# Neighbour maximum followed by three graph attention layers over 8192 nodes

A Trainium2 kernel in raw Bass, and a series of changes to it. Each change is traced through the code, then its result is given.

The first part takes, for every node, the feature maximum over its neighbours: 64 row tiles of `adj` are turned on the tensor engine, counted into `tally` in PSUM, and converted by the vector engine into row indices `idx` with up to 24 slots per node. The Pool queue gathers those rows from `x_ext`, which holds `x` and a row of `-BIG` for empty slots, while a second path selects rows by matmul into `sums` and folds them into `top` with `pair`, 32 pairs to a quad of 512 columns. `first_norm` then adds `x` and computes the statistics, and `attention_layer` is written for three layers over 16 column chunks. Every engine has its own instruction stream, and counted semaphores such as `sums_ready`, `sums_used`, `cnt_used` and `low_in` order the buffers that engines share within a part.

## The inputs

The reference program's inputs, by name, type and shape:

~~~text
x: float32 [8192, 128]
adj: int32 [8192, 8192]
L1_gnn_W: float32 [128, 128]
L1_gnn_a: float32 [256, 1]
L2_gnn_W: float32 [128, 128]
L2_gnn_a: float32 [256, 1]
L3_gnn_W: float32 [128, 128]
L3_gnn_a: float32 [256]
~~~

## The kernel

This version passes the check below. Parts that the changes do not touch are left out, as marked.

~~~python
from contextlib import ExitStack
import concourse.bass as bass
from concourse import mybir
F32 = mybir.dt.float32
BF16 = mybir.dt.bfloat16
FP8 = mybir.dt.float8e4
I32 = mybir.dt.int32
U32 = mybir.dt.uint32
U8 = mybir.dt.uint8
U16 = mybir.dt.uint16
ALU = mybir.AluOpType
ACT = mybir.ActivationFunctionType
AXX = mybir.AxisListType.X
P = 128
N = 8192
F = 128
T = N // P
WORD = 16
WPG = P // WORD
COLS = 2 * WPG
NW = N // WORD
EXPONENT = 0x7F800000
MORE = 8
DEEP = 4
SLOTS = 24
SIZES = (12, 3, 2, 2, 5)
GROUPS = len(SIZES)
FIRST = [sum(SIZES[:g]) for g in range(GROUPS)]
SURE = 2
HALF = SLOTS // 2
LATER = 2
SRT = (SLOTS + 7) // 8 * 8
CI = 512
NC = N // CI
TC = CI // P
STORE_AT = (0, 1, 3, 5)
STORES = TC * len(STORE_AT)
TRB = 8
PIECES = 4
PW = N // PIECES
HT = PW // P // TRB
COUNT_AT = {2: (0, 1), 3: (2,), 4: (3,), 5: (4,), 6: (5,), 7: (6, 7)}
BIG = 3.0e38
EPS = 1e-5
THR = 1e-4
TINY = 1e-30
QJ = T // 4
SPREAD_AT = 51
THETA_AT = 56
RATIO_AT = 8
CHAIN = 2
LN_EXP = "natural_log_exp_and_others"
STEPS_SET = "sigmoid_and_others"
WR = 8
AR = 4
AHEAD_AT = 1
LAG = 4
STEEP = 2.0 ** 30
EXPO_AT = 50
XW_AT = 36
NORM = 8
BEHIND = 4
GXP = 8
def hold(eng, sem, value):
    eng.wait_ge(sem, value)
    if not isinstance(value, int):
        eng.sem_inc(SPARE[0], 1)
SPARE = []
SEMS = []
class Phase:
# ... lines 71 to 75 left out
    def take(self, name):
        self.all.append(self.nc.alloc_semaphore(name=name))
        return self.all[-1]
# ... lines 79 to 82 left out
class Steps:
    def __init__(self, eng, sem, base=0):
        self.eng, self.sem, self.base, self.n = eng, sem, base, 0
    def did(self, ins):
        self.n += 1
        ins.then_inc(self.sem, 1)
    def settle(self):
        if self.base + self.n > 0:
            self.eng.wait_ge(self.sem, self.base + self.n)
    def do(self, ins):
        self.did(ins)
        self.settle()
class Tally:
    def __init__(self, eng, sem, start=0):
        self.eng, self.sem, self.n = eng, sem, 0
        self.reg = eng.alloc_register(f"tally_{sem.name}")
        eng.reg_mov(self.reg, start)
    def wait(self, n=1):
        self.eng.reg_add(self.reg, self.reg, n)
        hold(self.eng, self.sem, self.reg)
    def did(self, ins):
        self.n += 1
        ins.then_inc(self.sem, 1)
    def settle(self):
        n, self.n = self.n, 0
        self.wait(n)
    def do(self, ins):
        self.did(ins)
        self.settle()
def neighbour_max(nc, x, adj, mask_t, x_ext, nm, deg, consts):
    ident_b, ident, powers, code_no, firsts, found, due = consts
    with ExitStack() as ctx:
        sb = lambda n, s, d: ctx.enter_context(nc.sbuf_tensor(n, s, d))
        sem = SEMS[0]
        adjb = sb("adjb", [P, PIECES, PW], I32)
        stage = sb("stage", [P, 2, T, CI], FP8)
        lone = sb("lone", [P, 2, 2, CI], FP8)
# ... lines 120 to 139 left out
        ones = sb("ones", [P, 1], BF16)
        tp = [ctx.enter_context(nc.psum_tensor(f"tp{i}", [P, TRB, P], BF16)) for i in range(2)]
        tally = ctx.enter_context(nc.psum_tensor("tally", [P, T, COLS], F32))
        first_ps = ctx.enter_context(nc.psum_tensor("first_ps", [P, 2, CI], F32))
        sums = ctx.enter_context(nc.psum_tensor("sums", [P, 2, CI], F32))
        cnt, code_ps, before = tally[:, :, COLS - 1], tally[:, :, 0:WPG], tally[:, :, WPG:COLS - 1]
        turned_ps = tp[1][:, :, :].rearrange("p a b -> p (a b)").bitcast(F32)
        need_ps = tp[1][0:1, 0, 0:8].bitcast(F32)
        high = keys[:, 0:NW]
        low_half = adjb[:, :, :].bitcast(BF16).rearrange("p h (n two) -> p h n two", two=2)[:, :, :, 0]
        x_in = sem("x_in")
        x_copied = sem("x_copied")
        split = sem("split")
# ... lines 153 to 190 left out
        FJ = 32
# ... lines 192 to 195 left out
        def _(sp):
            sp.dma_start(nm[:, :, :], x.rearrange("(t p) f -> p t f", p=P)).then_inc(x_in, 16)
            for h in range(PIECES):
                sp.dma_start(adjb[:, h, :], adj[0:P, h * PW:(h + 1) * PW]).then_inc(adj_in[h], 16)
            with sp.Fori(1, T) as t:
                for h in range(PIECES):
                    hold(sp, transposed, (t - 1) * 8 + (h + 1) * HT)
                    sp.dma_start(adjb[:, h, :], adj[bass.ds(t * P, P), h * PW:(h + 1) * PW]).then_inc(adj_in[h], 16)
            sp.wait_ge(flag_ready, 1)
            more = sp.value_load(flag[0:1, 0:1], min_val=0, max_val=1)
            with sp.If(more != 0):
                with sp.Fori(0, T) as t:
                    hold(sp, fb_adj_used, t + 1)
                    sp.dma_start(fb_rows, adj[bass.ds(t * P, P), :]).then_inc(fb_adj, 16)
                    with sp.Fori(0, N // FJ) as s:
                        hold(sp, fb_step, (t * (N // FJ) + s) * 3 + 1)
                        sp.dma_start(
                            xb, x[bass.ds(s * FJ, FJ), :].rearrange("j f -> (j f)").partition_broadcast(P),
                        ).then_inc(fb_x, 16)
        @block.gpsimd
        def _(pool):
            pool.dma_start(x_ext[0:N, :], x).then_inc(x_copied, 16)
            pool.wait_ge(low_ready, 1)
            pool.dma_start(x_ext[N:N + 1, :], top[0:1, 0, 0:F]).then_inc(low_in, 16)
            pool.wait_ge(x_copied, 16)
            pool.wait_ge(low_in, 16)
            blanks = Tally(pool, blanked, 1)
            extra = Tally(pool, low_in, 16)
            pool.sem_inc(blanked, 1)
            for free in (upper_free, lower_free, rest_free):
                pool.sem_inc(free, 1)
            def gather(k, first, number, done):
                for s in range(first, first + number):
                    pool.indirect_dma_start(ring[:, s, :], None, x_ext,
                                            bass.IndirectOffsetOnAxis(ap=idx[:, k, s:s + 1], axis=0)).then_inc(done, 16)
            def report():
                extra.wait(0)
                blanks.wait(0)
                pool.sem_inc(rest_ready, 1)
            def tile(t, k, paced=True):
                def follow(part):
                    if paced:
# ... lines 238 to 274 left out
            def phase(t, q, k, turn=True, needs=True, pairs=None, quad=None):
                for e in range(8):
                    if turn:
                        if k == 0 and e == 0:
                            if quad > 0:
                                act.wait_ge(stage_out[q], quad * STORES * 16)
                        hold(act, transposed, t * 8 + e + 1)
                        nc.scalar.activation(stage[:, q, e * TRB:(e + 1) * TRB, k * P:(k + 1) * P],
                                             tp[e % 2][:, :, :].bitcast(U16), ACT.Sign, saturate=False).then_inc(evacuated, 1)
                    if e == 0 and needs:
                        hold(act, need_summed, t - 1)
                        nc.scalar.activation(need_i[0:1, k % 2, :], need_ps, ACT.Copy).then_inc(need_in, 1)
                    if pairs is not None and e + 1 in pairs[1]:
                        lone_pair(pairs[0] + e + 1, (e + 1) % 2)
                    if e in STORE_AT and t >= TC:
                        store(t // TC - 1, k * len(STORE_AT) + STORE_AT.index(e))
# ... lines 291 to 309 left out
        def _(pe):
            pe.wait_ge(split, 5)
            def turn(t, e):
# ... lines 313 to 318 left out
                last.then_inc(transposed, 1)
            def rows_in_need(s, k, turns):
                hold(pe, evacuated, (s + 2) * 8 + 2 if turns else T * 8 + 2)
                hold(pe, need_made, s + 1)
                nc.tensor.matmul(need_ps, ones[:, :], need[:, k % 2, :], start=True, stop=True).then_inc(need_summed, 1)
            def count(q, k, e):
                for g in range(e * TRB, (e + 1) * TRB):
                    last = nc.tensor.matmul(tally[:, g, :], stage[:, q, g, k * P:(k + 1) * P], powers[:, :], start=True, stop=True)
                return last
            def firsts_of(p, q, n):
                hold(pe, lone_made, p)
                for a in range(2):
                    last = nc.tensor.matmul(first_ps[:, a, :], firsts[:, :], stage[:, q, 2 * n + a, :], start=True, stop=True)
                last.then_inc(first_made, 1)
            def sum_pair(p, b, n):
                hold(pe, lone_made, p + 1)
                hold(pe, sums_used, p + 1)
                for a in range(2):
                    for part_ in range(3):
                        last = nc.tensor.matmul(sums[:, a, :], xs[:, part_, 2 * n + a, :], lone[:, b, a, :], start=(part_ == 0), stop=(part_ == 2))
                last.then_inc(sums_ready, 1)
            def turn_top(quad):
                hold(pe, top_merged, quad + 1)
                for k in range(TC):
                    last = nc.tensor.transpose(turned_ps[:, k * P:(k + 1) * P], merged[:, k * P:(k + 1) * P], ident[:, :])
                last.then_inc(top_turned, 1)
            def phase(t, q, k, turns=True, needs=True, quad=None, tops=True):
                for e in range(8):
                    if turns:
                        if e == 1 and needs:
                            hold(pe, need_in, t - 1)
                        if e == 1 and k == 0 and quad is not None and tops:
                            hold(pe, top_used, quad)
                        turn(t, e)
                    if e == 0 and needs:
                        rows_in_need(t - 2, k, turns)
                    n = 8 * k + e
                    if quad is not None:
                        p = quad * 32 + n
                        if k == 0 and e == 0 and tops:
                            firsts_of(p + 1, 1 - q, n + 1)
                            sum_pair(p, n % 2, n)
                            hold(pe, evacuated, t * 8 + 2 if turns else T * 8 + 2)
                            if needs:
                                hold(pe, need_in, t - 1)
                            turn_top(quad - 1)
                        else:
                            if n + 1 < 32:
                                firsts_of(p + 1, 1 - q, n + 1)
                            elif turns:
                                firsts_of(p + 1, q, 0)
                            sum_pair(p, n % 2, n)
                    elif k == TC - 1 and e == 7:
                        hold(pe, evacuated, t * 8 + 8 + 2)
                        for a in range(2):
                            last = nc.tensor.matmul(first_ps[:, a, :], firsts[:, :], stage[:, q, a, :], start=True, stop=True)
                        last.then_inc(first_made, 1)
                    if turns and e >= 2:
                        if e == 2:
                            hold(pe, cnt_used, t + 1)
                        hold(pe, evacuated, t * 8 + COUNT_AT[e][-1] + 1 + 2)
                        for block_ in COUNT_AT[e]:
                            last = count(q, k, block_)
                        if e == 7:
                            last.then_inc(counted, 1)
# ... lines 384 to 395 left out
        def _(dve):
            dve.sem_inc(sums_used, 1)
            dve.sem_inc(cnt_used, 1)
            steps = Steps(dve, dve_step)
            side = Steps(dve, side_step)
            tree = Steps(dve, ring_step)
            nc.vector.memset(top[0:1, 0, 0:F], -BIG).then_inc(low_ready, 1)
            steps.do(nc.vector.memset(ones[:, :], 1.0))
            steps.do(nc.vector.memset(need[:, :, :], 0.0))
            dve.wait_ge(x_in, 16)
            for k in range(3):
                nc.vector.tensor_copy(xs[:, k, :, :], nm[:, :, :]).then_inc(split, 1)
                dve.wait_ge(split, 2 * k + 1)
                if k < 2:
                    nc.vector.tensor_tensor(out=nm[:, :, :], in0=nm[:, :, :], in1=xs[:, k, :, :], op=ALU.subtract).then_inc(split, 1)
                    dve.wait_ge(split, 2 * k + 2)
            dve.wait_ge(low_in, 16)
            def pair(p, n):
                hold(dve, sums_ready, p + 1)
                if n == 0:
                    nc.vector.tensor_copy(top[:, :, :], sums[:, :, :]).then_inc(sums_used, 1)
                else:
                    nc.vector.tensor_tensor(out=top[:, :, :], in0=top[:, :, :], in1=sums[:, :, :], op=ALU.max).then_inc(sums_used, 1)
            def larger(to, first, second, number):
                tree.settle()
                return nc.vector.tensor_tensor(out=ring[:, to:to + number, :], in0=ring[:, first:first + number, :],
                                               in1=ring[:, second:second + number, :], op=ALU.max)
            def into(s, first, second):
                tree.settle()
                one = lambda i: nm[:, bass.ds(s, 1), :] if i is None else ring[:, i:i + 1, :]
                return nc.vector.tensor_tensor(out=nm[:, bass.ds(s, 1), :], in0=one(first), in1=one(second), op=ALU.max)
            def merge(quad):
                hold(dve, sums_used, (quad + 1) * (T // 2) + 1)
                nc.vector.tensor_tensor(out=merged[:, :], in0=top[:, 0, :], in1=top[:, 1, :], op=ALU.max).then_inc(top_merged, 1)
            def take_top(quad):
                hold(dve, top_turned, quad + 1)
                tiles = nm[:, bass.ds(quad * TC, TC), :].rearrange("p k f -> p (k f)")
                nc.vector.tensor_tensor(out=tiles, in0=tiles, in1=turned_ps, op=ALU.max).then_inc(top_used, 1)
            def phase(t, k, extracts=True, finishes=True, quad=None, tops=True):
                s = t - 1
                old = t - 3
                h = HALF
                tops = tops and quad is not None and k == 0
                def bits(ap):
                    return ap.bitcast(I32)
                def step(e):
                    if quad is not None:
                        pair(quad * 32 + 8 * k + e, 8 * k + e)
                x, y = codes[:, :], many[:, :]
                by_group = lambda ap: ap.rearrange("p (g w) -> p g w", w=WPG)
                if tops:
                    merge(quad - 1)
                if finishes:
                    hold(dve, gathered, (old + 1) * 16 * SIZES[0])
# ... lines 450 to 473 left out
                if extracts:
                    steps.settle()
                    side.settle()
                    nc.vector.tensor_tensor(out=by_group(x), in0=code_ps, in1=by_group(high), op=ALU.subtract).then_inc(cnt_used, 1)
                if finishes:
                    into(old, 0, 2).then_inc(lower_free, 1)
# ... lines 480 to 533 left out
                if extracts:
# ... lines 535 to 538 left out
                    steps.settle()
                    steps.did(nc.vector.tensor_tensor(out=base[:, :], in0=base[:, :], in1=bit[:, :], op=ALU.add))
                    nc.vector.tensor_copy(need[:, (k + 1) % 2, 0:GROUPS - SURE], pad[:, FIRST[SURE]:FIRST[-1] + 1:SIZES[SURE]]).then_inc(need_made, 1)
                    side.did(nc.vector.tensor_reduce(found[:, bass.ds(s, 1)], pad[:, 0:SLOTS], axis=AXX, op=ALU.add))
                    steps.settle()
                    side.settle()
                    steps.do(nc.vector.scalar_tensor_tensor(out=pad[:, :], in0=base[:, :], scalar=-127.0 - N, in1=pad[:, :], op0=ALU.add, op1=ALU.mult))
                    nc.vector.tensor_scalar(idx[:, (k + 1) % 2, :], pad[:, :], float(N), None, ALU.add).then_inc(idx_ready, 1)
            for t in range(1, TC):
                phase(t, t, finishes=t >= 3)
            for k in range(TC):
                phase(TC + k, k, quad=0, tops=False)
            for quad in range(2, NC):
                for k in range(TC):
# ... lines 553 to 565 left out
            steps.do(nc.vector.tensor_tensor(out=due[:, :], in0=due[:, :], in1=lowest[:, :], op=ALU.max))
            nc.vector.tensor_reduce(missed[:, :], due[:, :], axis=AXX, op=ALU.max).then_inc(missed_ready, 1)
            dve.wait_ge(missed_shared, 1)
            nc.vector.tensor_copy(flag[:, :], missed_all[:, :]).then_inc(flag_ready, 1)
# ... lines 570 to 573 left out
            with dve.If(more != 0):
# ... lines 575 to 577 left out
                with dve.Fori(0, T) as t:
                    hold(dve, fb_adj, (t + 1) * 16)
                    nc.vector.tensor_scalar(lim, fb_rows, 0.0, 2.0, ALU.not_equal, ALU.mult).then_inc(nm_done, 1)
                    hold(dve, nm_done, t * 3 + 1)
                    nc.vector.tensor_scalar(lim, lim, -1.0, BIG, ALU.add, ALU.mult).then_inc(nm_done, 1)
                    nc.vector.memset(ring[:, 0, :], -BIG).then_inc(nm_done, 1)
                    hold(dve, nm_done, t * 3 + 3)
# ... lines 585 to 597 left out
def first_norm(nc, x, X, deg, has, stats):
    with ExitStack() as ctx:
        sem = SEMS[0]
        bn = ctx.enter_context(nc.sbuf_tensor("bn0", [P, T, 6], F32))
        xin = ctx.enter_context(nc.sbuf_tensor("xin", [P, T, F], F32))
        x_in, step, bn_done, ag_done = sem("x_again"), sem("step0"), sem("bn_done"), sem("ag_done")
        block = ctx.enter_context(nc.Block())
        @block.sync
        def _(sp):
            sp.dma_start(xin[:, :, :], x.rearrange("(t p) f -> p t f", p=P)).then_inc(x_in, 16)
        @block.vector
        def _(dve):
            s = Steps(dve, step)
            s.do(nc.vector.tensor_scalar(has[:, :], deg[:, :], 1.0, None, ALU.min))
            s.do(nc.vector.tensor_tensor(out=X[:, :, :], in0=X[:, :, :], in1=has[:, :].unsqueeze(2).to_broadcast([P, T, F]), op=ALU.mult))
            dve.wait_ge(x_in, 16)
            s.do(nc.vector.tensor_tensor(out=X[:, :, :], in0=X[:, :, :], in1=xin[:, :, :], op=ALU.add))
            for t in range(T):
                nc.vector.bn_stats(bn[:, t, :], X[:, t, :]).then_inc(bn_done, 1)
            dve.wait_ge(bn_done, T)
            for t in range(T):
                nc.vector.bn_aggr(stats[:, t, :], bn[:, t, :]).then_inc(ag_done, 1)
            dve.wait_ge(ag_done, T)
def attention_layer(nc, layer, W, a_src, a_dst, mask_t, X, has, stats, rstd, ident, lastrow, nhd, dest, out=None):
    cut, fresh = layer == 1, layer <= 2
    with ExitStack() as ctx:
        sb = lambda n, s, d: ctx.enter_context(nc.sbuf_tensor(f"{n}_{layer}", s, d))
        names = [0]
        def sem(n):
            names[0] += 1
            return SEMS[0](f"{n}_{layer}")
        XT = sb("XT", [P, N], F32)
        GX = sb("GX", [P, T, F], F32)
        Wn = sb("Wn", [P, F], F32)
        WT = sb("WT", [P, F], F32)
        Wa = None if cut else sb("Wa", [P, F + 1], F32)
        A3 = sb("A3", [P, 3], F32)
        U3 = sb("U3", [P, 3], F32)
        Urep = sb("Urep", [P, P], F32)
        sdh = sb("sdh", [P, T, 3], F32)
        dm = sb("dm", [P, 2], F32)
        D = sb("D", [P, 2], F32)
        nb = sb("nb", [P, 3], F32)
        E = sb("E", [P, T], F32)
        G = sb("G", [P, T], F32)
        zc = sb("zc", [P, 1], F32)
        mrow = sb("mrow", [1, F + 1], F32)
        cm = None if cut else sb("cm", [P, P], F32)
        if cut:
            steep = sb("steep", [P, 1], F32)
            offset = sb("offset", [P, T], F32)
            lift = sb("lift", [P, P], BF16)
            three = sb("three", [P, P], BF16)
            ident16 = sb("ident16", [P, P], BF16)
            zcol = sb("zcol", [P, T], F32)
            qcol = sb("qcol", [P, T], F32)
            qz = sb("qz", [P, T + TC, 2], F32)
            colparts = sb("colparts", [P, T + TC, 3], BF16)
        bn = sb("bn", [P, TC, 6], F32)
        mv = sb("mv", [P, TC, 2], F32)
        rs = sb("rs", [P, TC], F32)
        epsc = sb("epsc", [P, 1], F32)
        banks = [ctx.enter_context(nc.psum_tensor(f"bank{i}_{layer}", [P, 512], F32)) for i in range(8)]
        m = sb("m", [P, 2, T, CI], FP8)
        mask_in = [[sem(f"mask_in{b}{k}") for k in range(4)] for b in range(2)]
        def load_mask(sp, c, b, k):
            src = mask_t[bass.ds(c, 1), :, :].rearrange("c p (t n) -> p (c t) n", n=CI)
            sp.dma_start(m[:, b, k * QJ:(k + 1) * QJ, :].bitcast(U8), src[:, k * QJ:(k + 1) * QJ, :]).then_inc(mask_in[b][k], 16)
        with ExitStack() as pctx:
            psem = lambda n: SEMS[0](f"{n}_{layer}")
            if cut:
                B = pctx.enter_context(nc.sbuf_tensor("B_1", [P, T], F32))
                low = pctx.enter_context(nc.sbuf_tensor("low_1", [P, 1], F32))
                rest = pctx.enter_context(nc.sbuf_tensor("rest_1", [P, T], F32))
            w_in, step, eps_made, rstd_made = psem("w_in"), psem("prep_step"), psem("eps_made"), psem("rstd_made")
            x_ready, tr, ev = psem("x_ready"), psem("tr"), psem("ev")
            wt_ps, wt_sb, u_ps, u_sb = psem("wt_ps"), psem("wt_sb"), psem("u_ps"), psem("u_sb")
            cm_sb, wa_ps = psem("cm_sb"), psem("wa_ps")
# ... lines 676 to 678 left out
            NG = T // 4
            @block.sync
            def _(sp):
                sp.dma_start(Wn[:, :], W).then_inc(w_in, 16)
                sp.dma_start(A3[:, 0:1], a_src).then_inc(w_in, 16)
                sp.dma_start(A3[:, 1:2], a_dst).then_inc(w_in, 16)
                for b in range(2):
                    for k in range(4):
                        load_mask(sp, b, b, k)
            @block.gpsimd
            def _(pool):
                pool.wait_ge(dm_sb, 1)
                nc.gpsimd.partition_all_reduce(D[:, 0:1 + cut], dm[:, 0:1 + cut], P, bass.bass_isa.ReduceOp.max).then_inc(d_all, 1)
            @block.tensor
            def _(pe):
                def weights():
                    pe.wait_ge(w_in, 48)
                    nc.tensor.transpose(banks[4][:, 0:P], Wn[:, :], ident[:, :]).then_inc(wt_ps, 1)
                    pe.wait_ge(wt_sb, 2)
                    nc.tensor.matmul(banks[5][:, 0:3], WT[:, :], A3[:, :], start=True, stop=True).then_inc(u_ps, 1)
                    if not cut:
                        pe.wait_ge(cm_sb, 1)
                        nc.tensor.matmul(banks[7][:, 0:F], cm[:, :], Wn[:, :], start=True, stop=True).then_inc(wa_ps, 1)
                    pe.wait_ge(u_sb, 2)
                def scores(g):
# ... lines 704 to 726 left out
            def _(act):
                nc.scalar.preload_act_table_set(LN_EXP)
                if fresh:
                    act.wait_ge(eps_made, 1)
                    nc.scalar.activation(rstd[:, :], stats[:, :, 1], ACT.Ln, bias=epsc[:, 0:1]).then_inc(rstd_made, 1)
                    act.wait_ge(rstd_made, 1)
                    nc.scalar.activation(rstd[:, :], rstd[:, :], ACT.Exp, scale=-0.5).then_inc(rstd_made, 1)
                for g in range(NG):
                    act.wait_ge(tr, g + 1)
                    nc.scalar.activation(XT[:, g * CI:(g + 1) * CI], banks[g % 4][:, :], ACT.Copy).then_inc(ev, 1)
                act.wait_ge(nb_sb, 1)
                nc.scalar.activation(E[:, :], sdh[:, :, 1], ACT.Exp, bias=nb[:, 0:1], scale=0.8).then_inc(egb, 1)
                nc.scalar.activation(G[:, :], sdh[:, :, 1], ACT.Exp, bias=nb[:, 1:2], scale=0.2).then_inc(egb, 1)
                if cut:
                    nc.scalar.activation(B[:, :], sdh[:, :, 1], ACT.Exp, bias=nb[:, 2:3]).then_inc(egb, 1)
                    nc.scalar.activation(qcol[:, :], zcol[:, :], ACT.Exp, scale=-0.8).then_inc(egb, 1)
# ... lines 743 to 836 left out
        z = None if cut else sb("z", [P, 2, CI], F32)
        nhc = None if cut else sb("nhc", [1, 2, CI], F32)
        z_ps, z_made, nh_in = sem("z_ps"), sem("z_made"), [sem("nh_in0"), sem("nh_in1")]
        if cut:
            above = sb("above", [P, AR, CI], FP8)
            u = sb("u", [P, 4, CI], FP8)
            den7 = sb("den7", [P, CI], F32)
            parts = sb("parts", [P, CI], BF16)
            now = sb("now", [P, TC, 3], BF16)
            xt = sb("xt", [P, CI], F32)
            den3 = sb("den3", [P, TC, 3], F32)
            den = sb("den", [P, TC], F32)
            logs = sb("logs", [P, TC], F32)
# ... lines 850 to 875 left out
        PO = CI // 2
        made = [0]
        def chunks(eng, chunk, end, say_last=False):
            chunk(0, 0, True)
            with eng.Fori(0, NC // 2 - 1) as it:
                chunk(it * 2 + 1, 1, False)
                chunk(it * 2 + 2, 0, False)
            if say_last:
                chunk(NC - 1, 1, False, True)
            else:
                chunk(NC - 1, 1, False)
            end(NC - 1, 1)
        @block.sync
        def _(sp):
            def store(c):
                hold(sp, x_normed, (c + 1) * TC)
                col = bass.ds(c * TC, TC)
                sp.dma_start(out.rearrange("(t p) f -> p t f", p=P)[:, col, :], X[:, col, :]).then_inc(out_written, 16)
            with sp.Fori(0, NC // 2 - 1) as it:
                for b in range(2):
                    for k in range(4):
                        hold(sp, w_made, (it * 2 + b) * T + (k + 1) * QJ)
                        load_mask(sp, it * 2 + b + 2, b, k)
                    if out is not None:
                        store(it * 2 + b)
            if out is not None:
                store(NC - 2)
                store(NC - 1)
                sp.wait_ge(out_written, NC * 16)
        if cut:
            @block.gpsimd
            def _(pool):
                chain_steps = Tally(pool, chain)
                def next_parts(c):
                    nc.gpsimd.tensor_copy(now[:, :, :], colparts[:, bass.ds(c * TC, TC), :]).then_inc(now_made, 1)
                def next_rowq(c):
                    nc.gpsimd.tensor_copy(rowq[:, :, :], qz[:, bass.ds(c * TC, TC), :]).then_inc(rowq_made, 1)
                next_rowq(0)
                next_parts(0)
                def chunk(c, b):
                    s = chain_steps
                    col = bass.ds(c * TC, TC)
                    hold(pool, den_taken, c + 1)
                    s.do(nc.gpsimd.tensor_tensor(out=den[:, :], in0=den3[:, :, 1], in1=qcol[:, col], op=ALU.mult))
                    s.do(nc.gpsimd.tensor_tensor(out=den[:, :], in0=den[:, :], in1=den3[:, :, 0], op=ALU.add))
                    hold(pool, parts_made, c + 1)
                    next_parts(c + 1)
                    hold(pool, limit_made, (c + 1) * TC)
                    next_rowq(c + 1)
                    hold(pool, post_used, c + 1)
                    nc.gpsimd.tensor_copy(xt[:, :], XT[:, bass.ds(c * CI, CI)]).then_inc(xt_made, 1)
                with pool.Fori(0, NC // 2) as it:
                    chunk(it * 2, 0)
                    chunk(it * 2 + 1, 1)
        else:
            @block.gpsimd
            def _(pool):
                def load(c, b):
                    pool.dma_start(nhc[0:1, b, :], nhd[:, bass.ds(c * CI, CI)]).then_inc(nh_in[b], 16)
                for b in range(2):
                    load(b, b)
                with pool.Fori(0, NC // 2 - 1) as it:
                    for b in range(2):
                        hold(pool, post_ps, it * 2 + b + 1)
                        load(it * 2 + b + 2, b)
        @block.tensor
        def _(pe):
# ... lines 943 to 971 left out
            def lifted_scores(c, b, j):
# ... lines 973 to 975 left out
                    hold(pe, mask_in[b][j // QJ], (c - b + 2) * 8)
                hold(pe, g_made, c * T + j + 1)
                out = lift_ps[j % 2]
                nc.tensor.matmul(out[:, :], three[:, :], parts[:, :], start=True, stop=False)
                nc.tensor.matmul(out[:, :], lift[:, :], m[:, b, j, :], start=False, stop=True).then_inc(lifted, 1)
            def denominators(c, b, j):
                for d in range(2):
                    g_in_order.wait()
                for d in range(2):
                    at = 64 * d
                    nc.tensor.matmul(banks[4][at:at + 8, :], dest["kg"][:, j + d, :], above[:, (j + d) % AR, :],
                                     start=(j == 0), stop=(j == T - 2), skip_group_check=True)
                    last = nc.tensor.matmul(banks[4][at + 32:at + 40, :], dest["km"][:, j + d, :], m[:, b, j + d, :],
                                            start=(j == 0), stop=(j == T - 2), skip_group_check=True)
                last.then_inc(g_used, 2)
            def ahead_of(c, b, state, scores):
                while state[0] < scores or (scores == T and state[1] < T):
                    if state[0] < T:
                        lifted_scores(c, b, state[0])
                        state[0] += 1
                    if state[0] - state[1] >= LAG or state[0] == T:
                        denominators(c, b, state[1])
                        state[1] += 2
            def turn_sums(c):
                hold(pe, den_sb, c + 1)
                if not isinstance(c, int) or c > 0:
                    hold(pe, post_used, c)
                for k in range(TC):
                    last = nc.tensor.matmul(den_ps[:, 3 * k:3 * k + 3], den7[:, k * P:(k + 1) * P], dest["sel"][:, :, 0], start=True, stop=True)
                last.then_inc(den_turned, 1)
            def turn_limits(c):
# ... lines 1007 to 1010 left out
                last.then_inc(theta_turned, 1)
            def chunk(c, b, first, last_chunk=False):
                if first:
                    row_terms(0)
# ... lines 1015 to 1049 left out
        def _(act):
# ... lines 1051 to 1062 left out
            def chunk(c, b, first):
                hold(act, q_used, c + 1)
                hold(act, z_ps, c + 1)
                nc.scalar.activation(z[:, b, :], banks[7][:, :], ACT.Relu, bias=D[:, 0:1]).then_inc(z_made, 1)
                hold(act, z_made, c + 1)
                nc.scalar.activation(qb[:, b, :], z[:, b, :], ACT.Exp, scale=-0.8).then_inc(q_ready, 1)
# ... lines 1069 to 1083 left out
            def limits(c, b, expo_of=None):
                nc.scalar.preload_act_table_set(STEPS_SET)
                for j in range(T):
                    if j == XW_AT and expo_of is not None:
                        take_xw(expo_of)
                    if j == EXPO_AT and expo_of is not None:
                        expo(expo_of)
                    above_free.wait()
                    hold(act, lifted, c * T + j + 1)
                    nc.scalar.activation(above[:, j % AR, :], lift_ps[j % 2][:, :], ACT.Sigmoid, bias=offset[:, j:j + 1], saturate=False).then_inc(g_made, 1)
                hold(act, g_used, AR + (c + 1) * T)
                nc.scalar.activation(den7[:, :], banks[4][:, :], ACT.Copy).then_inc(den_sb, 1)
                nc.scalar.preload_act_table_set(LN_EXP)
                hold(act, den_turned, c + 1)
                hold(act, ratio_made, c + 1)
                nc.scalar.activation(den3[:, :, :].rearrange("p k n -> p (k n)"), den_ps, ACT.Copy).then_inc(den_taken, 1)
                hold(act, den_taken, c + 1)
                hold(act, rowq_made, c + 1)
# ... lines 1102 to 1145 left out
        def _(dve):
# ... lines 1147 to 1219 left out
            def chunk(c, b, first, last_chunk=False):
# ... lines 1221 to 1225 left out
                if cut:
# ... lines 1227 to 1233 left out
                    for j in range(T):
                        if RATIO_AT <= j < RATIO_AT + 3:
                            ratio_step(c, b, j - RATIO_AT)
                        if j + 1 < T:
                            keep(j + 1)
                        u_done.wait()
                        w_free.wait()
                        nc.vector.scalar_tensor_tensor(out=w[:, j % WR, :], in0=q, scalar=E[:, j:j + 1], in1=u[:, j % 4, :],
                                                       op0=ALU.max, op1=ALU.mult).then_inc(w_made, 1)
                        if j == 36 and not first:
                            post(c - 1, 1 - b)
                        if j == 48 and not first:
                            post_rest(c - 1, 1 - b)
                else:
                    for j in range(T):
                        if j % QJ == 0:
                            hold(dve, mask_in[b][j // QJ], wait_of(c, b))
                        if first and j % GXP == 2 and j + GXP < T + 2:
                            weigh(j // GXP + 1)
                        w_free.wait()
                        nc.vector.scalar_tensor_tensor(out=w[:, j % WR, :], in0=q, scalar=E[:, j:j + 1], in1=m[:, b, j, :],
                                                       op0=ALU.max, op1=ALU.mult).then_inc(w_made, 1)
                        if j == 24 and not first:
                            post(c - 1, 1 - b)
# ... lines 1258 to 1267 left out
                post_rest(c, b)
                if not cut:
                    standardise(c)
            chunks(dve, chunk, end, True)
def program(nc, x, adj, W1, a1, W2, a2, W3, a3, out):
    mask_t = nc.dram_tensor("mask_t", [NC, P, T * CI], U8, kind="Internal").ap()
    x_ext = nc.dram_tensor("x_ext", [N + 1, F], F32, kind="Internal").ap()
    nhd = nc.dram_tensor("nhd", [1, N], F32, kind="Internal").ap()
    with ExitStack() as ctx:
        SPARE[:] = [ctx.enter_context(nc.semaphore("spare"))]
        sb = lambda n, s, d: ctx.enter_context(nc.sbuf_tensor(n, s, d))
        X = sb("X", [P, T, F], F32)
        ident = sb("ident", [P, P], F32)
# ... lines 1281 to 1286 left out
        with Phase(nc), ExitStack() as c0:
            sb0 = lambda n, s, d: c0.enter_context(nc.sbuf_tensor(n, s, d))
            ident_b = sb0("ident_b", [P, P], BF16)
            powers = sb0("powers", [P, COLS], BF16)
            code_no = sb0("code_no", [P, NW], I32)
            firsts = sb0("firsts", [P, P], BF16)
            with ExitStack() as c1:
                power_i = c1.enter_context(nc.sbuf_tensor("power_i", [P, WPG], I32))
                earlier = c1.enter_context(nc.sbuf_tensor("earlier", [P, WPG - 1], F32))
                firsts_f = c1.enter_context(nc.sbuf_tensor("firsts_f", [P, WPG, WORD], F32))
                made, used, again = (SEMS[0](n) for n in ("made", "used", "again"))
                block = c1.enter_context(nc.Block())
                @block.gpsimd
                def _(pool):
                    s = Steps(pool, made)
                    s.do(nc.gpsimd.memset(ident[:, :], 0.0))
                    s.do(nc.gpsimd.affine_select(out=ident[:, :], in_=ident[:, :], compare_op=ALU.not_equal, fill=1.0, base=0, pattern=[[-1, P]], channel_multiplier=1))
                    s.do(nc.gpsimd.memset(lastrow[:, :], 0.0))
                    s.do(nc.gpsimd.affine_select(out=lastrow[:, :], in_=lastrow[:, :], compare_op=ALU.not_equal, fill=1.0, base=-(P - 1), pattern=[[0, P]], channel_multiplier=1))
                    s.do(nc.gpsimd.iota(power_i[:, :], pattern=[[-WORD, WPG]], base=127, channel_multiplier=1))
                    pool.wait_ge(used, 2)
                    power_f = power_i[:, :].bitcast(F32)
                    s.do(nc.gpsimd.affine_select(out=power_f, in_=power_f, compare_op=ALU.is_ge, fill=0.0, base=0, pattern=[[-WORD, WPG]], channel_multiplier=1))
                    s.do(nc.gpsimd.affine_select(out=power_f, in_=power_f, compare_op=ALU.is_ge, fill=0.0, base=WORD - 1, pattern=[[WORD, WPG]], channel_multiplier=-1))
                    s.do(nc.gpsimd.iota(code_no[:, :], pattern=[[1, NW]], base=0, channel_multiplier=0))
                    s.do(nc.gpsimd.memset(earlier[:, :], 1.0))
                    s.do(nc.gpsimd.affine_select(out=earlier[:, :], in_=earlier[:, :], compare_op=ALU.is_ge, fill=0.0, base=WORD - 1, pattern=[[WORD, WPG - 1]], channel_multiplier=-1))
                    s.do(nc.gpsimd.memset(firsts_f[:, :, :], -1.0))
                    for op, fill, base, pattern, sign in (
                            (ALU.is_ge, 0.0, -1, [[-WORD, WPG], [-1, WORD]], 1),
                            (ALU.is_ge, 0.0, WORD - 1, [[WORD, WPG], [0, WORD]], -1),
                            (ALU.is_ge, -1.0, 0, [[-WORD, WPG], [0, WORD]], 1),
                            (ALU.not_equal, 1.0, 0, [[-WORD, WPG], [-1, WORD]], 1)):
                        s.do(nc.gpsimd.affine_select(out=firsts_f[:, :, :], in_=firsts_f[:, :, :], compare_op=op, fill=fill, base=base, pattern=pattern, channel_multiplier=sign))
                    s.do(nc.gpsimd.memset(sel[:, :, :], 0.0))
                    for k in range(3):
                        rows = range(3 * k, (3, 6, 7)[k])
                        for at in range(0, P, 32):
                            for r in rows:
                                s.do(nc.gpsimd.affine_select(out=sel[:, k, :], in_=sel[:, k, :], compare_op=ALU.not_equal, fill=1.0, base=-(at + r), pattern=[[0, 1]], channel_multiplier=1))
                @block.vector
                def _(dve):
                    dve.wait_ge(made, 5)
                    nc.vector.tensor_copy(ident_b[:, :], ident[:, :]).then_inc(used, 1)
                    nc.vector.tensor_scalar(power_i[:, :], power_i[:, :], 23, None, ALU.logical_shift_left).then_inc(used, 1)
                    dve.wait_ge(made, 7)
                    nc.vector.tensor_copy(powers[:, 0:WPG], power_i[:, :].bitcast(F32)).then_inc(again, 1)
                    nc.vector.memset(powers[:, COLS - 1:COLS], 1.0).then_inc(again, 1)
                    dve.wait_ge(made, 10)
                    nc.vector.tensor_copy(powers[:, WPG:COLS - 1], earlier[:, :]).then_inc(again, 1)
                    dve.wait_ge(made, 15)
                    nc.vector.tensor_copy(firsts[:, :], firsts_f[:, :, :].rearrange("p w b -> p (w b)")).then_inc(again, 1)
                    dve.wait_ge(again, 4)
            neighbour_max(nc, x, adj, mask_t, x_ext, X, deg, (ident_b, ident, powers, code_no, firsts, has, rstd))
            first_norm(nc, x, X, deg, has, stats)
        with Phase(nc), ExitStack() as c2:
            nohas = c2.enter_context(nc.sbuf_tensor("nohas", [P, T], F32))
            nhT = c2.enter_context(nc.sbuf_tensor("nhT", [T, P], F32))
            tps = c2.enter_context(nc.psum_tensor("tps", [T, P], F32))
            a, b, c, d = (SEMS[0](n) for n in ("nh_a", "nh_b", "nh_c", "nh_d"))
            block = c2.enter_context(nc.Block())
            @block.vector
            def _(dve):
                nc.vector.tensor_scalar(nohas[:, :], has[:, :], -1.0, 1.0, ALU.mult, ALU.add).then_inc(a, 1)
                dve.wait_ge(b, 1)
                nc.vector.tensor_copy(nhT[:, :], tps[:, :]).then_inc(c, 1)
            @block.tensor
            def _(pe):
                pe.wait_ge(a, 1)
                nc.tensor.transpose(tps[:, :], nohas[:, :], ident[:, :]).then_inc(b, 1)
            @block.sync
            def _(sp):
                sp.wait_ge(c, 1)
                sp.dma_start(nhd.rearrange("o (t p) -> (o t) p", p=P), nhT[:, :]).then_inc(d, 16)
                sp.wait_ge(d, 16)
# ... lines 1362 to 1371 left out
_INS = ["x", "adj", "L1_gnn_W", "L1_gnn_a", "L2_gnn_W", "L2_gnn_a", "L3_gnn_W", "L3_gnn_a"]
def kernel(**inputs):
# ... lines 1374 to 1378 left out
    for name in _INS:
# ... lines 1380 to 1383 left out
        args.append(nc.dram_tensor(f"in_{name}", a.shape, mybir.dt.from_np(a.dtype), kind="ExternalInput").ap())
    out = nc.dram_tensor("out", (N, F), F32, kind="ExternalOutput").ap()
# ... lines 1386 to 1389 left out
~~~

## The check

Each version is built for the chip and then run in the instruction-level simulator with its race detector on. The run must end, and the outputs must be finite and agree with the reference within bounds. A version can fail by a data race (a PSUM bank conflict among them), a semaphore race, a deadlock, NaN or inf, wrong values, a read of memory that it has not written, or a refusal by the build. The simulator fills memory that was never written with NaN and refuses most reads of bytes that still belong to an earlier tile.

## Change 1, to the kernel above

~~~diff
--- before.py
+++ after.py
@@ -143,6 +143,8 @@
         first_ps = ctx.enter_context(nc.psum_tensor("first_ps", [P, 2, CI], F32))
         sums = ctx.enter_context(nc.psum_tensor("sums", [P, 2, CI], F32))
         cnt, code_ps, before = tally[:, :, COLS - 1], tally[:, :, 0:WPG], tally[:, :, WPG:COLS - 1]
+        spare_sums = tally[:, :, :].rearrange("p t c -> p (t c)")[:, 0:2 * CI].rearrange("p (a n) -> p a n", a=2)
+        sums_of = lambda n, lasts: spare_sums if lasts and n > TC * 2 and n % 2 else sums[:, :, :]
         turned_ps = tp[1][:, :, :].rearrange("p a b -> p (a b)").bitcast(F32)
         need_ps = tp[1][0:1, 0, 0:8].bitcast(F32)
         high = keys[:, 0:NW]
@@ -330,12 +332,15 @@
                 for a in range(2):
                     last = nc.tensor.matmul(first_ps[:, a, :], firsts[:, :], stage[:, q, 2 * n + a, :], start=True, stop=True)
                 last.then_inc(first_made, 1)
-            def sum_pair(p, b, n):
+            def sum_pair(p, b, n, lasts=False):
                 hold(pe, lone_made, p + 1)
-                hold(pe, sums_used, p + 1)
+                if lasts and n == TC * 2 + 1:
+                    pe.wait_ge(cnt_used, T + 1)
+                hold(pe, sums_used, p if lasts and n > TC * 2 else p + 1)
+                out = sums_of(n, lasts)
                 for a in range(2):
                     for part_ in range(3):
-                        last = nc.tensor.matmul(sums[:, a, :], xs[:, part_, 2 * n + a, :], lone[:, b, a, :], start=(part_ == 0), stop=(part_ == 2))
+                        last = nc.tensor.matmul(out[:, a, :], xs[:, part_, 2 * n + a, :], lone[:, b, a, :], start=(part_ == 0), stop=(part_ == 2))
                 last.then_inc(sums_ready, 1)
             def turn_top(quad):
                 hold(pe, top_merged, quad + 1)
@@ -367,7 +372,7 @@
                                 firsts_of(p + 1, 1 - q, n + 1)
                             elif turns:
                                 firsts_of(p + 1, q, 0)
-                            sum_pair(p, n % 2, n)
+                            sum_pair(p, n % 2, n, not turns)
                     elif k == TC - 1 and e == 7:
                         hold(pe, evacuated, t * 8 + 8 + 2)
                         for a in range(2):
@@ -410,12 +415,13 @@
                     nc.vector.tensor_tensor(out=nm[:, :, :], in0=nm[:, :, :], in1=xs[:, k, :, :], op=ALU.subtract).then_inc(split, 1)
                     dve.wait_ge(split, 2 * k + 2)
             dve.wait_ge(low_in, 16)
-            def pair(p, n):
+            def pair(p, n, lasts):
+                sums = sums_of(n, lasts)
                 hold(dve, sums_ready, p + 1)
                 if n == 0:
-                    nc.vector.tensor_copy(top[:, :, :], sums[:, :, :]).then_inc(sums_used, 1)
+                    nc.vector.tensor_copy(top[:, :, :], sums).then_inc(sums_used, 1)
                 else:
-                    nc.vector.tensor_tensor(out=top[:, :, :], in0=top[:, :, :], in1=sums[:, :, :], op=ALU.max).then_inc(sums_used, 1)
+                    nc.vector.tensor_tensor(out=top[:, :, :], in0=top[:, :, :], in1=sums, op=ALU.max).then_inc(sums_used, 1)
             def larger(to, first, second, number):
                 tree.settle()
                 return nc.vector.tensor_tensor(out=ring[:, to:to + number, :], in0=ring[:, first:first + number, :],
@@ -440,7 +446,7 @@
                     return ap.bitcast(I32)
                 def step(e):
                     if quad is not None:
-                        pair(quad * 32 + 8 * k + e, 8 * k + e)
+                        pair(quad * 32 + 8 * k + e, 8 * k + e, quad == NC - 1)
                 x, y = codes[:, :], many[:, :]
                 by_group = lambda ap: ap.rearrange("p (g w) -> p g w", w=WPG)
                 if tops:
~~~

In the last quad, odd pairs past `TC * 2` accumulate in `spare_sums`, a view of `tally`, and `sum_pair` waits for one fewer `sums_used`. Two things are to be checked: whether every read of `tally` is over and no `count` follows once `cnt_used` reaches `T + 1`, and whether `not turns` and `quad == NC - 1` select the same buffer for each pair, safely under the looser `sums_used` wait.

`dve.sem_inc(cnt_used, 1)` and one increment for each of the 64 extracted tiles bring `cnt_used` to 65, which is `T + 1`. `count` overwrites `tally` after `hold(pe, cnt_used, t + 1)`, so this semaphore already releases those bytes, and `count` stands under `if turns`. The view spans 64 × 16 = 1024 fp32, two whole banks. The first place holds.

With `turns` false, n = 31 issues no next `firsts_of`, so that quad is the last, `NC - 1`, and both engines call `sums_of` with the same n. For n = 10, `hold(pe, sums_used, p ...)` is met by the opening increment and pairs 0 to p - 2, the last of which, n = 8, read `sums`. The PSUM buffers are safe.

`pair` also reads and rewrites `top`, and its one wait is `hold(dve, sums_ready, p + 1)`. That implied pair p - 1 complete only while `sum_pair` required `sums_used` of p + 1. Now the sums for n = 10 can be ready while the maximum of n = 9 is still writing `top`. The Trainium skill's VectorE page says program order does not make such a read safe, so `top` is raced.

Verdict: it fails with a data race.

Result: the version failed with a data race.

~~~text
RaceCondition: Single-core race (core 0)
READ(top) without proper synchronization with prior op WRITE(top) which is DVE instruction #3271, but this READ is only synchronized with DVE instructions through #3270.
Prior Instruction I-25376 : DVE TensorTensor wait:S[sums_ready]>=490 out=[dt.float32@top_set:[[1024, 128], [1, 1024]]] in=[dt.float32@top_set:[[1024, 128], [1, 1024]], dt.float32@tally_set:[[1024, 128], [1, 1024]]] op=AluOpType.max  update:S[sums_used]++1
Current Instruction I-25380 : DVE TensorTensor wait:S[sums_ready]>=491 out=[dt.float32@top_set:[[1024, 128], [1, 1024]]] in=[dt.float32@top_set:[[1024, 128], [1, 1024]], dt.float32@sums_set:[[1024, 128], [1, 1024]]] op=AluOpType.max  update:S[sums_used]++1
~~~

## Change 2, to the kernel above

This one passes the check and is taken as given; a later change starts from it.

~~~diff
--- before.py
+++ after.py
@@ -399,7 +399,7 @@
             steps = Steps(dve, dve_step)
             side = Steps(dve, side_step)
             tree = Steps(dve, ring_step)
-            nc.vector.memset(top[0:1, 0, 0:F], -BIG).then_inc(low_ready, 1)
+            nc.vector.memset(top[:, 0, 0:F], -BIG).then_inc(low_ready, 1)
             steps.do(nc.vector.memset(ones[:, :], 1.0))
             steps.do(nc.vector.memset(need[:, :, :], 0.0))
             dve.wait_ge(x_in, 16)
~~~

## Change 3, to the kernel above

~~~diff
--- before.py
+++ after.py
@@ -110,7 +110,7 @@
         self.did(ins)
         self.settle()
 def neighbour_max(nc, x, adj, mask_t, x_ext, nm, deg, consts):
-    ident_b, ident, powers, code_no, firsts, found, due = consts
+    ident_b, ident, powers, code_no, firsts, blank, found, due = consts
     with ExitStack() as ctx:
         sb = lambda n, s, d: ctx.enter_context(nc.sbuf_tensor(n, s, d))
         sem = SEMS[0]
@@ -216,7 +216,7 @@
         def _(pool):
             pool.dma_start(x_ext[0:N, :], x).then_inc(x_copied, 16)
             pool.wait_ge(low_ready, 1)
-            pool.dma_start(x_ext[N:N + 1, :], top[0:1, 0, 0:F]).then_inc(low_in, 16)
+            pool.dma_start(x_ext[N:N + P, :], top[:, 0, 0:F]).then_inc(low_in, 16)
             pool.wait_ge(x_copied, 16)
             pool.wait_ge(low_in, 16)
             blanks = Tally(pool, blanked, 1)
@@ -542,8 +542,8 @@
                     side.did(nc.vector.tensor_reduce(found[:, bass.ds(s, 1)], pad[:, 0:SLOTS], axis=AXX, op=ALU.add))
                     steps.settle()
                     side.settle()
-                    steps.do(nc.vector.scalar_tensor_tensor(out=pad[:, :], in0=base[:, :], scalar=-127.0 - N, in1=pad[:, :], op0=ALU.add, op1=ALU.mult))
-                    nc.vector.tensor_scalar(idx[:, (k + 1) % 2, :], pad[:, :], float(N), None, ALU.add).then_inc(idx_ready, 1)
+                    steps.do(nc.vector.scalar_tensor_tensor(out=pad[:, :], in0=base[:, :], scalar=blank[:, 0:1], in1=pad[:, :], op0=ALU.add, op1=ALU.mult))
+                    nc.vector.tensor_scalar(idx[:, (k + 1) % 2, :], pad[:, :], blank[:, 1:2], None, ALU.add).then_inc(idx_ready, 1)
             for t in range(1, TC):
                 phase(t, t, finishes=t >= 3)
             for k in range(TC):
@@ -1271,7 +1271,7 @@
             chunks(dve, chunk, end, True)
 def program(nc, x, adj, W1, a1, W2, a2, W3, a3, out):
     mask_t = nc.dram_tensor("mask_t", [NC, P, T * CI], U8, kind="Internal").ap()
-    x_ext = nc.dram_tensor("x_ext", [N + 1, F], F32, kind="Internal").ap()
+    x_ext = nc.dram_tensor("x_ext", [N + P, F], F32, kind="Internal").ap()
     nhd = nc.dram_tensor("nhd", [1, N], F32, kind="Internal").ap()
     with ExitStack() as ctx:
         SPARE[:] = [ctx.enter_context(nc.semaphore("spare"))]
@@ -1290,10 +1290,12 @@
             powers = sb0("powers", [P, COLS], BF16)
             code_no = sb0("code_no", [P, NW], I32)
             firsts = sb0("firsts", [P, P], BF16)
+            blank = sb0("blank", [P, 2], F32)
             with ExitStack() as c1:
                 power_i = c1.enter_context(nc.sbuf_tensor("power_i", [P, WPG], I32))
                 earlier = c1.enter_context(nc.sbuf_tensor("earlier", [P, WPG - 1], F32))
                 firsts_f = c1.enter_context(nc.sbuf_tensor("firsts_f", [P, WPG, WORD], F32))
+                blank_i = c1.enter_context(nc.sbuf_tensor("blank_i", [P, 1], I32))
                 made, used, again = (SEMS[0](n) for n in ("made", "used", "again"))
                 block = c1.enter_context(nc.Block())
                 @block.gpsimd
@@ -1318,6 +1320,7 @@
                             (ALU.is_ge, -1.0, 0, [[-WORD, WPG], [0, WORD]], 1),
                             (ALU.not_equal, 1.0, 0, [[-WORD, WPG], [-1, WORD]], 1)):
                         s.do(nc.gpsimd.affine_select(out=firsts_f[:, :, :], in_=firsts_f[:, :, :], compare_op=op, fill=fill, base=base, pattern=pattern, channel_multiplier=sign))
+                    s.do(nc.gpsimd.iota(blank_i[:, :], pattern=[[0, 1]], base=N, channel_multiplier=1))
                     s.do(nc.gpsimd.memset(sel[:, :, :], 0.0))
                     for k in range(3):
                         rows = range(3 * k, (3, 6, 7)[k])
@@ -1336,8 +1339,12 @@
                     nc.vector.tensor_copy(powers[:, WPG:COLS - 1], earlier[:, :]).then_inc(again, 1)
                     dve.wait_ge(made, 15)
                     nc.vector.tensor_copy(firsts[:, :], firsts_f[:, :, :].rearrange("p w b -> p (w b)")).then_inc(again, 1)
-                    dve.wait_ge(again, 4)
-            neighbour_max(nc, x, adj, mask_t, x_ext, X, deg, (ident_b, ident, powers, code_no, firsts, has, rstd))
+                    dve.wait_ge(made, 16)
+                    nc.vector.tensor_copy(blank[:, 1:2], blank_i[:, :]).then_inc(again, 1)
+                    dve.wait_ge(again, 5)
+                    nc.vector.tensor_scalar(blank[:, 0:1], blank[:, 1:2], -1.0, -127.0, ALU.mult, ALU.add).then_inc(again, 1)
+                    dve.wait_ge(again, 6)
+            neighbour_max(nc, x, adj, mask_t, x_ext, X, deg, (ident_b, ident, powers, code_no, firsts, blank, has, rstd))
             first_norm(nc, x, X, deg, has, stats)
         with Phase(nc), ExitStack() as c2:
             nohas = c2.enter_context(nc.sbuf_tensor("nohas", [P, T], F32))
~~~

Empty slots now gather a separate blank row per partition, using `blank` for the index and a DMA of `top[:, 0, 0:F]` into P extra rows of `x_ext`. Two things are to be checked: whether all partitions of `top` that the DMA reads have been written with `-BIG`, and whether `blank` is complete and yields right `idx` values for both filled and empty slots.

`nc.vector.memset(top[0:1, 0, 0:F], -BIG).then_inc(low_ready, 1)` is untouched and writes 128 floats on partition 0. `pool.wait_ge(low_ready, 1)` then releases a DMA whose source is now `top[:, 0, 0:F]`, 128 floats on each of 128 partitions. The copies and maxima in `pair` write the other partitions, but they follow `dve.wait_ge(low_in, 16)`, and those 16 increments are this DMA's own completion. None of them can come before it. On partitions 1 to 127 the DMA reads 127 × 128 = 16256 floats of `top` that nothing has yet written.

`blank` itself is right. The `iota` of `blank_i` is the sixteenth step on `made`, and both columns are finished at `again` 6. A filled slot gives base - 127 - (N + p) + (N + p), the old base - 127, and an empty slot gives N + p, inside the enlarged `x_ext`.

The break is thus the DMA's read of `top`. On a chip it would be harmful as well: rows N + 1 to N + 127 would hold arbitrary bytes, and empty slots would feed them into the maximum.

Verdict: it reads memory that it has not written, or goes out of bounds.

Result: the version read memory that it had not written, or went out of bounds.

~~~text
RuntimeError: Attempt to read data for sbuf tensor top (id: 26) accessed memory that's partially uninitialized
~~~

## Change 4, on top of change 2

~~~diff
--- before.py
+++ after.py
@@ -110,7 +110,7 @@
         self.did(ins)
         self.settle()
 def neighbour_max(nc, x, adj, mask_t, x_ext, nm, deg, consts):
-    ident_b, ident, powers, code_no, firsts, found, due = consts
+    ident_b, ident, powers, code_no, firsts, blank, found, due = consts
     with ExitStack() as ctx:
         sb = lambda n, s, d: ctx.enter_context(nc.sbuf_tensor(n, s, d))
         sem = SEMS[0]
@@ -542,8 +542,8 @@
                     side.did(nc.vector.tensor_reduce(found[:, bass.ds(s, 1)], pad[:, 0:SLOTS], axis=AXX, op=ALU.add))
                     steps.settle()
                     side.settle()
-                    steps.do(nc.vector.scalar_tensor_tensor(out=pad[:, :], in0=base[:, :], scalar=-127.0 - N, in1=pad[:, :], op0=ALU.add, op1=ALU.mult))
-                    nc.vector.tensor_scalar(idx[:, (k + 1) % 2, :], pad[:, :], float(N), None, ALU.add).then_inc(idx_ready, 1)
+                    steps.do(nc.vector.scalar_tensor_tensor(out=pad[:, :], in0=base[:, :], scalar=blank[:, 0:1], in1=pad[:, :], op0=ALU.add, op1=ALU.mult))
+                    nc.vector.tensor_scalar(idx[:, (k + 1) % 2, :], pad[:, :], blank[:, 1:2], None, ALU.add).then_inc(idx_ready, 1)
             for t in range(1, TC):
                 phase(t, t, finishes=t >= 3)
             for k in range(TC):
@@ -1271,7 +1271,7 @@
             chunks(dve, chunk, end, True)
 def program(nc, x, adj, W1, a1, W2, a2, W3, a3, out):
     mask_t = nc.dram_tensor("mask_t", [NC, P, T * CI], U8, kind="Internal").ap()
-    x_ext = nc.dram_tensor("x_ext", [N + 1, F], F32, kind="Internal").ap()
+    x_ext = nc.dram_tensor("x_ext", [N + P, F], F32, kind="Internal").ap()
     nhd = nc.dram_tensor("nhd", [1, N], F32, kind="Internal").ap()
     with ExitStack() as ctx:
         SPARE[:] = [ctx.enter_context(nc.semaphore("spare"))]
@@ -1290,10 +1290,12 @@
             powers = sb0("powers", [P, COLS], BF16)
             code_no = sb0("code_no", [P, NW], I32)
             firsts = sb0("firsts", [P, P], BF16)
+            blank = sb0("blank", [P, 2], F32)
             with ExitStack() as c1:
                 power_i = c1.enter_context(nc.sbuf_tensor("power_i", [P, WPG], I32))
                 earlier = c1.enter_context(nc.sbuf_tensor("earlier", [P, WPG - 1], F32))
                 firsts_f = c1.enter_context(nc.sbuf_tensor("firsts_f", [P, WPG, WORD], F32))
+                blank_i = c1.enter_context(nc.sbuf_tensor("blank_i", [P, 1], I32))
                 made, used, again = (SEMS[0](n) for n in ("made", "used", "again"))
                 block = c1.enter_context(nc.Block())
                 @block.gpsimd
@@ -1318,6 +1320,7 @@
                             (ALU.is_ge, -1.0, 0, [[-WORD, WPG], [0, WORD]], 1),
                             (ALU.not_equal, 1.0, 0, [[-WORD, WPG], [-1, WORD]], 1)):
                         s.do(nc.gpsimd.affine_select(out=firsts_f[:, :, :], in_=firsts_f[:, :, :], compare_op=op, fill=fill, base=base, pattern=pattern, channel_multiplier=sign))
+                    s.do(nc.gpsimd.iota(blank_i[:, :], pattern=[[0, 1]], base=N, channel_multiplier=1))
                     s.do(nc.gpsimd.memset(sel[:, :, :], 0.0))
                     for k in range(3):
                         rows = range(3 * k, (3, 6, 7)[k])
@@ -1336,8 +1339,12 @@
                     nc.vector.tensor_copy(powers[:, WPG:COLS - 1], earlier[:, :]).then_inc(again, 1)
                     dve.wait_ge(made, 15)
                     nc.vector.tensor_copy(firsts[:, :], firsts_f[:, :, :].rearrange("p w b -> p (w b)")).then_inc(again, 1)
-                    dve.wait_ge(again, 4)
-            neighbour_max(nc, x, adj, mask_t, x_ext, X, deg, (ident_b, ident, powers, code_no, firsts, has, rstd))
+                    dve.wait_ge(made, 16)
+                    nc.vector.tensor_copy(blank[:, 1:2], blank_i[:, :]).then_inc(again, 1)
+                    dve.wait_ge(again, 5)
+                    nc.vector.tensor_scalar(blank[:, 0:1], blank[:, 1:2], -1.0, -127.0, ALU.mult, ALU.add).then_inc(again, 1)
+                    dve.wait_ge(again, 6)
+            neighbour_max(nc, x, adj, mask_t, x_ext, X, deg, (ident_b, ident, powers, code_no, firsts, blank, has, rstd))
             first_norm(nc, x, X, deg, has, stats)
         with Phase(nc), ExitStack() as c2:
             nohas = c2.enter_context(nc.sbuf_tensor("nohas", [P, T], F32))
~~~

Empty slots now take their index from a per-partition `blank`, from N to N + P - 1, and `x_ext` grows to N + P rows. Two things are to be checked: whether the `made` and `again` counts order `blank_i` and both columns of `blank` before their readers, and whether every row of `x_ext` that `idx` can name is written before the gathers.

The Pool steps before `blank_i` number fifteen: seven through the two `power_f` selects, three for `code_no` and `earlier`, five for `firsts_f`. The new `iota` is step 16, and `dve.wait_ge(made, 16)` precedes its reader. The copy into `blank[:, 1:2]` is the fifth `again`, `dve.wait_ge(again, 5)` precedes the `tensor_scalar` that reads it, and `dve.wait_ge(again, 6)` closes the block. Both columns are complete, with N + p and -(N + p) - 127.

A filled slot multiplies by a `pad` of 1 and gets base - 127 as before. An empty slot multiplies by 0 and gets N + p, which is row 8192 on partition 0 and rows 8193 to 8319 on partitions 1 to 127. Two DMAs fill `x_ext`: one writes rows 0 to 8191 from `x`, and `pool.dma_start(x_ext[N:N + 1, :], top[0:1, 0, 0:F])` writes row 8192 alone.

In the version it starts from, `top` holds `-BIG` on every partition, yet only partition 0 is copied. The 127 rows behind row 8192 stay unwritten, so they are NaN in the simulator. `indirect_dma_start` reads them through `idx` for the empty slots that it gathers on partitions 1 to 127, so the gather moves NaN out of `x_ext`.

Verdict: it produces NaN or inf.

Result: the version produced NaN or inf.

~~~text
NonfiniteError: x_ext has 8064 nan elements, 49.21875% of the runs that the gather moves
~~~
